# A change to a kernel

A Trainium2 kernel in raw Bass. Each change is traced through the code before it is run; then its result is given, and at the end why.

## The inputs

From the reference program:

~~~python
kernel_name = 'mk_xattn_ffn_d2_seqx_r4_b0ce83'
~~~

The reference program's inputs, by name, type and shape:

~~~text
x: float32 [16, 128, 256]
ctx_768: float32 [16, 128, 192]
L0_xattn_ln1_g: float32 [256]
L0_xattn_ln1_b: float32 [256]
L0_xattn_ln2_g: float32 [192]
L0_xattn_ln2_b: float32 [192]
L0_xattn_Wq: float32 [256, 256]
L0_xattn_bq: float32 [256]
L0_xattn_Wk: float32 [192, 256]
L0_xattn_bk: float32 [256]
L0_xattn_Wv: float32 [192, 256]
L0_xattn_bv: float32 [256]
L0_xattn_Wo: float32 [256, 256]
L0_xattn_bo: float32 [256]
L0_ffn_slot_init: float32 [64, 256]
L0_ffn_slot_scale: float32 [64, 1]
L0_ffn_w1: float32 [128, 512]
L0_ffn_b1: float32 [128]
L0_ffn_w2: float32 [64, 128]
L0_ffn_b2: float32 [64]
L0_ffn_gru_wih: float32 [768, 256]
L0_ffn_gru_whh: float32 [768, 256]
L0_ffn_gru_bih: float32 [768]
L0_ffn_gru_bhh: float32 [768]
L0_ffn_wv: float32 [256, 256]
L0_ffn_bv: float32 [256]
L0_ffn_wo: float32 [256, 256]
L0_ffn_bo: float32 [256]
L0_ffn_tau: float32 [1]
L1_xattn_Wq: float32 [256, 256]
L1_xattn_bq: float32 [256]
L1_xattn_Wk: float32 [192, 256]
L1_xattn_bk: float32 [256]
L1_xattn_Wv: float32 [192, 256]
L1_xattn_bv: float32 [256]
L1_xattn_W1: float32 [256, 512]
L1_xattn_b1: float32 [512]
L1_xattn_W2: float32 [512, 256]
L1_xattn_b2: float32 [256]
L1_ffn_gate_w: float32 [8, 256]
L1_ffn_w13_weight: float32 [8, 1024, 256]
L1_ffn_w2_weight: float32 [8, 256, 512]
~~~

## The kernel

This version passes the check below. Parts that the changes do not touch are left out, as marked.

~~~python
from contextlib import ExitStack
import numpy as np
import concourse.bass as bass
from concourse import mybir
F32 = mybir.dt.float32
ALU = mybir.AluOpType
ACT = mybir.ActivationFunctionType
AXX = mybir.AxisListType.X
P = 128
B, S, D = 16, 128, 256
DC = 192
KD = D // P
GB = 4
GT = GB * S
NG = B // GB
NSLOT, TOPK = 64, 8
NH, HD = 16, 16
HT8 = P // HD
H1 = 2 * D
NE, INTER = 8, 512
NGRP, NPICK = 4, 2
ROW = D + NE
NT = B * S * NPICK // P + NE - 1
EPS = 1e-5
NEG = -3.0e38
def columns(parts):
    at, out = 0, {}
    for name, n in parts:
        out[name] = (at, n)
        at += n
    return out, at
KEEP, KEEP_N = columns([
    ("ident", P), ("ones", P), ("ones_half", 2 * 32), ("head_mask", HT8), ("half_mask", 2),
    ("ln1_g", KD), ("ln1_b", KD), ("ln2_g", KD), ("ln2_b", KD), ("bq", KD), ("bv", KD),
    ("b1", 1), ("bih", 6), ("bhh", 6), ("fbv", KD), ("abq", KD), ("abk", KD), ("ab1", H1 // P), ("row_next", 1), ("hole_row", 1),
    ("w1", 4 * P), ("w2", NSLOT), ("wih", KD * 3 * D), ("aWq", KD * D), ("aWk", KD * D), ("aWv", KD * D),
    ("aW1", KD * H1), ("aW2", H1 // P * D), ("gate", KD * NE),
    ("upper", P), ("col_no", P), ("before_group", NGRP * NGRP), ("before_expert", NE * NE), ("tile_start", B), ("tile_no", NT), ("tile_first", NT), ("expert_no", NE),
])
KEEP_A = KEEP["w1"][0]
FOLD, FOLD_N = columns([
    ("WqT", KD * D), ("WkT", KD * D), ("Wq", KD * D), ("Wo", KD * D), ("WvT", KD * D), ("Wv", KD * D),
    ("whh", KD * 3 * D), ("fwv", KD * D), ("fwoT", KD * D), ("slots", KD * NSLOT),
])
ROWS, ROWS_N = columns([
    ("bo", D), ("slot_scale", NSLOT), ("b2", NSLOT), ("tau", 1), ("fbo", D), ("abv", D), ("ab2", D),
])
def build(nc, x_d, ctx_d, ctxT_d, keep_d, fold_d, rows_d, experts_d, x3_d, xh_d, out_d):
    with ExitStack() as stack:
        def sb(name, shape, dt=F32):
            return stack.enter_context(nc.sbuf_tensor(name, shape, dt))
        def sem(name):
            return stack.enter_context(nc.semaphore(name))
        ps = stack.enter_context(nc.psum_tensor("ps", [P, 8, 512], F32))
        EXP_N = KD * 2 * INTER + INTER // P * D
        experts = sb("experts", [P, NE * EXP_N])
        carve_at = [NE // 2 * EXP_N]
        def carve(n):
            at = carve_at[0]
            carve_at[0] += n
            assert carve_at[0] <= NE * EXP_N
            return experts[:, at:at + n]
        keep = sb("keep", [P, KEEP_N])
        rows = sb("rows", [P, ROWS_N])
        ring = sb("ring", [P, 6 * 1024])
        def kept(name, t=1):
            at, n = KEEP[name]
            v = keep[:, at:at + n]
            return v.rearrange("p (t n) -> p t n", t=t) if t > 1 else v
        def fold(name, t=KD):
            at, n = FOLD[name]
            return ring[:, at:at + n].rearrange("p (t n) -> p t n", t=t)
        def row(name):
            at, n = ROWS[name]
            return rows[:, at:at + n]
# ... lines 76 to 92 left out
        a, b, c, d, e, f, XT0, X0, XH0 = (carve(1024) for _ in range(9))
        KT, Q1, YT = (carve(1024).rearrange("p (t n) -> p t n", t=KD) for _ in range(3))
        X0, XH0 = (v.rearrange("p (t n) -> p t n", t=GB) for v in (X0, XH0))
        X1, XH3, X4, XH4 = (sb(t, [P, GB, D]) for t in ("X1", "XH3", "X4", "XH4"))
        V1 = sb("V1", [P, GB, 2, D])
        spare_hf = sb("HF", [P, H1 // P * GT])
        spare_ot = sb("OT", [P, KD * GT])
        def split(v, t):
            return v.rearrange("p (t n) -> p t n", t=t)
        HF, OT, xT0 = split(spare_hf[:, :], H1 // P), split(spare_ot[:, :], KD), split(XT0, KD)
        xT1 = sb("xT1", [P, KD, GT])
        C = split(a[:, 0:GB * DC], GB)
        CH, CT, Q, V = split(b, GB), split(c, KD), split(d, KD), split(e, GB)
        PR, PT = split(f[:, 0:512], GB), split(f[:, 512:1024], GB)
        HT = f[:, 0:512]
        LG, LK, EX, MK = (split(a[:, 256 * n:256 * n + 256], GB) for n in range(4))
        AL, RW = split(b[:, 0:256], GB), b[:, 256:512]
        AT = b[:, 512:1024].rearrange("p (h o n) -> p h o n", h=2, o=2)
        GI, NN = split(c[:, 0:512], KD), split(c[:, 512:1024], KD)
        RZ = split(d, 2)
        DF, SN = split(e[:, 0:512], KD), split(e[:, 512:1024], KD)
        SV = split(f[:, 512:1024], 2)
        KB = [split(ring[:, 1024 * n:1024 * n + 1024], HT8) for n in range(2)]
        PP = [split(ring[:, 1024 * n:1024 * n + 1024], HT8) for n in range(2, 4)]
        PQ = [split(ring[:, 1024 * n:1024 * n + 1024], HT8) for n in range(4, 6)]
# ... lines 118 to 129 left out
        PICKS = NPICK * B
# ... lines 131 to 147 left out
        blank = sb("blank", [P, ROW])
# ... lines 149 to 152 left out
        row_in, row_out = ([sb(f"{t}{u}", [P, 1], mybir.dt.int32) for u in range(2)] for t in ("row_in", "row_out"))
        at = KEEP["wih"][0]
        assert KEEP["aW2"][0] + KEEP["aW2"][1] - at >= 2 * (ROW + D + 2 * INTER)
        XI = [keep[:, at + ROW * n:at + ROW * (n + 1)] for n in range(2)]
        at += 2 * ROW
        XIT = [keep[:, at + D * n:at + D * n + D].rearrange("p (k n) -> p k n", k=KD) for n in range(2)]
        at += 2 * D
        HA = [keep[:, at + INTER * n:at + INTER * n + INTER] for n in range(2)]
        HAT = [keep[:, at + INTER * n:at + INTER * n + INTER].rearrange("p (k n) -> p k n", k=INTER // P) for n in range(2, 4)]
        YO = [spare_ot[:, D * n:D * n + D] for n in range(2)]
        keep_in, fold_in, rows_in = sem("keep_in"), sem("fold_in"), sem("rows_in")
        keep_in2 = sem("keep_in2")
        x_in, c_in, y_in, stored = (sem(t) for t in ("x_in", "c_in", "y_in", "stored"))
        names = ("xh ch ch_pad xT_ps xT cT_ps cT q_ps q v_ps v s_ps nm p pT_ps pT o_ps "
                 "xh2 xT2_ps xT2 h_ps h lg_ps top ex al aT_ps aT si_ps gi gx_ps rz rz_act n_pre n_act sn sv_ps sv fo_ps x2 "
                 "xh3 xb xT3_ps xT3 k_ps k v1_ps v1 q1_ps q1 f_ps f y_ps xh4 xT4_ps xT4 gl_ps gl "
                 "kb sc_ps sub exp pt_ps pt ot_ps ot")
        names += "".join(f" var_{m} rs_{m}" for m in norms)
        s = {n: sem("s_" + n) for n in names.split()}
        fold_ps, fold_ok = sem("fold_ps"), sem("fold_ok")
        v1_zero, half_set = sem("v1_zero"), sem("half_set")
        blank_set, hot_ok, placed = sem("blank_set"), sem("hot_ok"), sem("placed")
        early_in, late_in = ([sem(f"expert_in{n}") for n in range(h * NE // 2, (h + 1) * NE // 2)] for h in range(2))
        weights_ok, weights_in, asked = sem("weights_ok"), sem("weights_in"), sem("asked")
        g_diff, g_exp, picks, counted, routed = (sem(t) for t in ("g_diff", "g_exp", "picks", "counted", "routed"))
        xi_in = [sem(f"xi_in{u}") for u in range(2)]
        xt_ps, xt, gu_ps, silu, act_ok, ha_ps, ha, y_ps, y_ok, picked_ok, no_ok, turns, added = (
            sem("e_" + t) for t in ("xt_ps", "xt", "gu_ps", "silu", "act_ok", "ha_ps", "ha", "y_ps", "y_ok", "picked_ok", "no_ok", "turns", "added"))
        out_done = sem("out_done")
        x_g = x_d.rearrange("(g b) p d -> g p b d", b=GB)
        c_g = ctx_d.rearrange("(g b) p d -> g p b d", b=GB)
        x3_g, xh_g = (t.rearrange("(g b) p d -> g p b d", b=GB)
                       for t in (v[0:B * S, 0:D].rearrange("(b p) d -> b p d", b=B) for v in (x3_d, xh_d)))
        LAST, UNITS = NG - 1, 2 * GB
        AHEAD = 4
        XT_PS, Y_PS = ps[:, 4, 0:D], [ps[:, 5 + u, 0:D] for u in range(2)]
        def tiles_of(eng, step):
            with eng.Fori(0, (NT - 3) // 2) as m:
                step(2 * m + 1, 1, m)
                step(2 * m + 2, 0, m + 1)
        def bank(k):
            return ps[:, k, :]
        def attend_bank(u):
            return 7 if u < UNITS - 1 else 3
        def halves(k):
            return ps[:, k:k + 2, :].rearrange("p t (h n) -> p (t h) n", h=2)
        block = stack.enter_context(nc.Block())
        @block.sync
        def _(sp):
            def rows_of(m, first=False):
                if not first:
                    sp.wait_ge(s["x2"], m)
                sp.dma_start(X0, x_g[m]).then_inc(x_in, 16)
                sp.dma_start(C, c_g[m]).then_inc(c_in, 16)
            def context_of(m, first=False):
                if not first:
                    sp.wait_ge(s["v1_ps"], m)
                sp.dma_start(YT, ctxT_d[m]).then_inc(y_in, 16)
            def store(n):
                sp.wait_ge(s["xh4"], n + 1)
                sp.dma_start(x3_g[n], X4[:, :, :]).then_inc(stored, 16)
                sp.dma_start(xh_g[n], XH4[:, :, :]).then_inc(stored, 16)
            rows_of(0, first=True)
            sp.dma_start(keep[:, 0:KEEP_A], keep_d[:, 0:KEEP_A]).then_inc(keep_in, 16)
            sp.dma_start(ring[:, 0:FOLD_N], fold_d).then_inc(fold_in, 16)
            sp.dma_start(rows[:, :], rows_d.partition_broadcast(P)).then_inc(rows_in, 16)
            sp.dma_start(keep[:, KEEP_A:KEEP_N], keep_d[:, KEEP_A:KEEP_N]).then_inc(keep_in2, 16)
            context_of(0, first=True)
            for n in range(NE // 2):
                sp.dma_start(experts[:, n * EXP_N:(n + 1) * EXP_N], experts_d[n]).then_inc(early_in[n], 16)
            with sp.Fori(0, LAST) as n:
                rows_of(n + 1)
                context_of(n + 1)
                store(n)
            sp.wait_ge(s["x2"], NG)
            for n in range(NE // 2):
                if n == NE // 2 - 1:
                    sp.wait_ge(s["sc_ps"], UNITS * NG)
                sp.dma_start(experts[:, (NE // 2 + n) * EXP_N:(NE // 2 + n + 1) * EXP_N], experts_d[NE // 2 + n]).then_inc(late_in[n], 16)
            store(LAST)
            sp.wait_ge(weights_ok, 1)
            sp.dma_start(xh_d[0:B * S, D:ROW].rearrange("(b p) e -> p b e", b=B), prob).then_inc(weights_in, 16)
            sp.wait_ge(added, 16 * NT)
            sp.dma_start(out_d.rearrange("(g b) p d -> g (b p d)", g=B), x3_d[0:B * S, :].rearrange("(g p) d -> g (p d)", g=B)).then_inc(out_done, 16)
            sp.wait_ge(out_done, 16)
        @block.gpsimd
        def _(pool):
            def root(n, name):
                pool.wait_ge(s["var_" + name], n + 1)
                pool.tensor_tensor(var[name][:, :], var[name][:, :], minus_half[:, :], ALU.pow).then_inc(s["rs_" + name], 1)
            def roots_in(m):
                root(m, "xh")
                pool.memset(CH[:, :, DC:D], 0.0).then_inc(s["ch_pad"], 1)
                root(m, "ch")
            def spread_keys(n, u):
                bb, t = u // 2, u % 2
                if u == 0:
                    pool.wait_ge(s["k"], n + 1)
                if u >= 2:
                    pool.wait_ge(s["sc_ps"], UNITS * n + u - 1)
                pool.tensor_tensor(KB[u % 2], KT[:, t, bb * S:(bb + 1) * S].unsqueeze(1).broadcast_to([P, HT8, S]),
                                   kept("head_mask").unsqueeze(2).broadcast_to([P, HT8, S]), ALU.mult).then_inc(s["kb"], 1)
            def add_bias(n):
                pool.wait_ge(s["xh3"], n + 1)
                pool.tensor_tensor(X1[:, :, :], X1[:, :, :],
                                   row("ab2").unsqueeze(1).broadcast_to([P, GB, D]), ALU.add).then_inc(s["xb"], 1)
            pool.memset(minus_half[:, :], -0.5).then_inc(half_set, 1)
            pool.wait_ge(half_set, 1)
            pool.memset(blank[:, :], 0.0).then_inc(blank_set, 1)
            roots_in(0)
            pool.memset(V1[:, :, :, :], 0.0).then_inc(v1_zero, 1)
            pool.wait_ge(rows_in, 16)
            root(0, "xh2")
            root(0, "xh3")
            with pool.Fori(0, LAST) as n:
                spread_keys(n, 0)
                roots_in(n + 1)
                for u in range(1, 6):
                    spread_keys(n, u)
                root(n + 1, "xh2")
                spread_keys(n, 6)
                spread_keys(n, 7)
                add_bias(n)
                root(n, "xh4")
                root(n + 1, "xh3")
            for u in range(UNITS):
                spread_keys(LAST, u)
            add_bias(LAST)
            root(LAST, "xh4")
            def fetch(t, u):
                if not isinstance(t, int) or t >= 2:
                    pool.wait_ge(picked_ok, t - 1)
                    pool.wait_ge(xt_ps, t - 1)
                    pool.sem_inc(asked, 1)
                pool.indirect_dma_start(out=XI[u], out_offset=None, in_=xh_d,
                                        in_offset=bass.IndirectOffsetOnAxis(ap=row_in[u][:, 0:1], axis=0)).then_inc(xi_in[u], 16)
            def add(t, u):
                pool.wait_ge(y_ok, t + 3)
                if not isinstance(t, int) or t:
                    pool.wait_ge(added, 16 * t)
                pool.wait_ge(no_ok, t + 1)
                pool.sem_inc(turns, 1)
                pool.indirect_dma_start(out=x3_d, out_offset=bass.IndirectOffsetOnAxis(ap=row_out[u][:, 0:1], axis=0),
                                        in_=YO[u], in_offset=None, compute_op=ALU.add).then_inc(added, 16)
            pool.wait_ge(stored, 32 * (NG + 1))
            pool.wait_ge(weights_in, 16)
            pool.wait_ge(routed, 1)
            for t in range(AHEAD + 1):
                fetch(t, t % 2)
            add(0, 0)
            with pool.Fori(0, (NT - 1 - AHEAD) // 2) as m:
                for t, u in ((2 * m + AHEAD + 1, 1), (2 * m + AHEAD + 2, 0)):
                    fetch(t, u)
# ... lines 306 to 309 left out
        def _(act):
            def rows_turned(m):
                act.wait_ge(s["xT_ps"], m + 1)
                act.copy(xT0, ps[:, 0:2, :]).then_inc(s["xT"], 1)
            def context_turned(m):
                act.wait_ge(s["cT_ps"], m + 1)
                act.copy(CT[:, 0, :], bank(2))
                act.copy(CT[:, 1, :], bank(7)).then_inc(s["cT"], 1)
            def query(m):
                act.wait_ge(s["q_ps"], m + 1)
                for t in range(KD):
                    ins = act.activation(Q[:, t, :], bank(1 + t), ACT.Identity, bias=q_col[:, t:t + 1], scale=kept("ln2_g")[:, t:t + 1])
                ins.then_inc(s["q"], 1)
            def exp_scores(m):
                act.wait_ge(s["nm"], m + 1)
                for t in range(GB):
                    ins = act.activation(PR[:, t, :], bank(2)[:, t * S:(t + 1) * S], ACT.Exp, bias=nm[:, t:t + 1],
                                         scale=float(D) ** -0.5, accum_out=sm[:, t:t + 1])
                ins.then_inc(s["p"], 1)
            def probs_turned(m):
                act.wait_ge(s["pT_ps"], m + 1)
                act.copy(PT, split(bank(2), GB)).then_inc(s["pT"], 1)
            def rows2_turned(m):
                act.wait_ge(s["xT2_ps"], m + 1)
                act.copy(xT0[:, 0, :], bank(2))
                act.copy(xT0[:, 1, :], bank(0)).then_inc(s["xT2"], 1)
            def hidden(m):
                act.wait_ge(s["h_ps"], m + 1)
                act.activation(HT, bank(1), ACT.Gelu, bias=b1_col[:, 0:1], scale=1.0).then_inc(s["h"], 1)
            def exp_logits(m):
                act.wait_ge(s["top"], m + 1)
                for t in range(GB):
                    ins = act.activation(EX[:, t, :], LG[:, t, :], ACT.Exp, bias=nm[:, t:t + 1], scale=inv_tau[:, 0:1])
                ins.then_inc(s["ex"], 1)
            def shares_turned(m):
                act.wait_ge(s["aT_ps"], m + 1)
                for o in range(2):
                    ins = act.activation(AT[:, :, o, :], bank(0)[:, 0:2 * P].rearrange("p (h n) -> p h n", h=2),
                                         ACT.Copy, scale=kept("half_mask")[:, o:o + 1])
                ins.then_inc(s["aT"], 1)
            def gates(m):
                act.wait_ge(s["rz"], m + 1)
                act.activation(RZ, RZ, ACT.Sigmoid).then_inc(s["rz_act"], 1)
            def candidate(m):
                act.wait_ge(s["n_pre"], m + 1)
                for t in range(KD):
                    ins = act.activation(NN[:, t, :], NN[:, t, :], ACT.Tanh, bias=kept("bih")[:, 4 + t:5 + t], scale=1.0)
                ins.then_inc(s["n_act"], 1)
            def key(n):
                act.wait_ge(s["k_ps"], n + 1)
                for k in range(KD):
                    ins = act.activation(KT[:, k, :], bank(5 + k), ACT.Identity, bias=kept("abk")[:, k:k + 1], scale=1.0)
                ins.then_inc(s["k"], 1)
            def rows3_turned(n):
                act.wait_ge(s["xT3_ps"], n + 1)
                act.copy(xT1[:, :, :], ps[:, 3:5, :]).then_inc(s["xT3"], 1)
            def query1(n):
                act.wait_ge(s["q1_ps"], n + 1)
                for t in range(KD):
                    ins = act.activation(Q1[:, t, :], bank(3 + t), ACT.Identity, bias=kept("abq")[:, t:t + 1], scale=1.0)
                ins.then_inc(s["q1"], 1)
            def exp1(n, u):
                act.wait_ge(s["sub"], UNITS * n + u + 1)
                act.activation(PP[u % 2], PP[u % 2], ACT.Exp, scale=float(HD) ** -0.5).then_inc(s["exp"], 1)
            def probs1_turned(n, u):
                act.wait_ge(s["pt_ps"], UNITS * n + u + 1)
                if u >= 2:
                    act.wait_ge(s["ot_ps"], UNITS * n + u - 1)
                act.copy(PQ[u % 2], ps[:, 5:7, :].rearrange("p t (h n) -> p (t h) n", h=4)).then_inc(s["pt"], 1)
            def hidden1(n):
                for m in range(H1 // P):
                    act.wait_ge(s["f_ps"], H1 // P * n + m + 1)
                    ins = act.activation(HF[:, m, :], bank(3 + m), ACT.Relu, bias=kept("ab1")[:, m:m + 1], scale=1.0)
                ins.then_inc(s["f"], 1)
            def rows4_turned(n):
                act.wait_ge(s["xT4_ps"], n + 1)
                act.copy(xT1[:, :, :], ps[:, 3:5, :]).then_inc(s["xT4"], 1)
            act.wait_ge(keep_in, 16)
            rows_turned(0)
            context_turned(0)
            act.wait_ge(blank_set, 1)
            act.dma_start(x3_d[B * S:B * S + P, :], blank[:, 0:D]).then_inc(stored, 16)
            act.dma_start(xh_d[B * S:B * S + P, :], blank[:, :]).then_inc(stored, 16)
            act.wait_ge(fold_ok, 2)
            query(0)
            exp_scores(0)
            probs_turned(0)
            act.wait_ge(keep_in2, 16)
            key(0)
            rows2_turned(0)
            hidden(0)
            exp_logits(0)
            shares_turned(0)
            gates(0)
            candidate(0)
            with act.Fori(0, LAST) as n:
                rows3_turned(n)
                query1(n)
                rows_turned(n + 1)
                context_turned(n + 1)
                exp1(n, 0)
                query(n + 1)
                probs1_turned(n, 0)
                exp1(n, 1)
                exp_scores(n + 1)
                probs1_turned(n, 1)
# ... lines 416 to 425 left out
                exp1(n, 7)
                exp_logits(n + 1)
                probs1_turned(n, 7)
                hidden1(n)
                shares_turned(n + 1)
                gates(n + 1)
                candidate(n + 1)
                key(n + 1)
                rows4_turned(n)
            rows3_turned(LAST)
            query1(LAST)
            for u in range(UNITS):
                exp1(LAST, u)
                probs1_turned(LAST, u)
            hidden1(LAST)
            rows4_turned(LAST)
            act.sem_inc(turns, 1)
            act.sem_inc(y_ok, 2)
            act.wait_ge(g_diff, 1)
            act.activation(prob, prob, ACT.Exp).then_inc(g_exp, 1)
            def turned(t, u):
                act.wait_ge(xt_ps, t + 1)
                act.copy(XIT[u], XT_PS.rearrange("p (k n) -> p k n", k=KD)).then_inc(xt, 1)
            def gate(t, u):
                act.wait_ge(gu_ps, t + 1)
                act.activation(HA[u], ps[:, 2 * u, :], ACT.Silu).then_inc(silu, 1)
            def answer(t, u):
                act.wait_ge(y_ps, t + 1)
                act.wait_ge(turns, t + 1)
                act.copy(YO[u], Y_PS[u]).then_inc(y_ok, 1)
            def step(t, u, half):
                turned(t + 2, u)
                gate(t + 1, 1 - u)
                answer(t - 1, 1 - u)
# ... lines 460 to 469 left out
        def _(pe):
            def mm(out, pairs):
                for k, (w, m) in enumerate(pairs):
                    ins = pe.matmul(out, w, m, start=(k == 0), stop=(k == len(pairs) - 1))
                return ins
            def turn(out, t):
                return pe.transpose(out, t, ident)
            def turn_rows(src, banks):
                for k, o in enumerate(banks):
                    for t in range(GB):
                        ins = turn(bank(o)[:, t * S:(t + 1) * S], src[:, t, k * P:(k + 1) * P])
                return ins
            def turn_x(m):
                pe.wait_ge(s["xh"], m + 1)
                turn_rows(XH0, (0, 1)).then_inc(s["xT_ps"], 1)
            def turn_context(m):
                pe.wait_ge(s["ch"], m + 1)
                pe.wait_ge(s["ch_pad"], m + 1)
                turn_rows(CH, (2, 7)).then_inc(s["cT_ps"], 1)
            def query(m):
                pe.wait_ge(s["xT"], m + 1)
                pe.wait_ge(s["cT"], m + 1)
                for h in range(KD):
                    ins = mm(bank(1 + h), [(qk[:, k, h * P:(h + 1) * P], xT0[:, k, :]) for k in range(KD)])
                ins.then_inc(s["q_ps"], 1)
            def value(m):
                pe.wait_ge(s["q"], m + 1)
                for t in range(GB):
                    ins = mm(halves(0)[:, t, :], [(CT[:, k, t * S:(t + 1) * S], vo[:, k, :]) for k in range(KD)])
                ins.then_inc(s["v_ps"], 1)
            def score(m):
                pe.wait_ge(s["q"], m + 1)
                for t in range(GB):
                    tok = slice(t * S, (t + 1) * S)
                    ins = mm(bank(2)[:, tok], [(Q[:, k, tok], CT[:, k, tok]) for k in range(KD)])
                ins.then_inc(s["s_ps"], 1)
            def turn_probs(m):
                pe.wait_ge(s["p"], m + 1)
                for t in range(GB):
                    ins = turn(bank(2)[:, t * S:(t + 1) * S], PR[:, t, :])
                ins.then_inc(s["pT_ps"], 1)
            def attend(m):
                pe.wait_ge(s["pT"], m + 1)
                pe.wait_ge(s["v"], m + 1)
                for t in range(GB):
                    ins = mm(halves(0)[:, t, :], [(PT[:, t, :], V[:, t, :])])
                ins.then_inc(s["o_ps"], 1)
            def turn_x2(m):
                pe.wait_ge(s["xh2"], m + 1)
                turn_rows(XH0, (2, 0)).then_inc(s["xT2_ps"], 1)
            def hidden(m):
                pe.wait_ge(s["xT2"], m + 1)
                mm(bank(1), [(w1[:, k, :], xT0[:, k, :]) for k in range(KD)]).then_inc(s["h_ps"], 1)
            def logits(m):
                pe.wait_ge(s["h"], m + 1)
                for t in range(GB):
                    ins = mm(bank(2)[:, t * NSLOT:(t + 1) * NSLOT], [(HT[:, t * S:(t + 1) * S], kept("w2"))])
                ins.then_inc(s["lg_ps"], 1)
# ... lines 528 to 537 left out
            def gates(m):
                pe.wait_ge(s["aT"], m + 1)
                pe.wait_ge(s["gi"], m + 1)
                for g, o in enumerate((0, 2, 1)):
                    for h in range(KD):
                        at = (g * KD + h) * P
                        ins = mm(bank(o)[:, h * 256:(h + 1) * 256], [(kept("wih", KD)[:, k, at:at + P], GI[:, k, :]) for k in range(KD)])
                ins.then_inc(s["gx_ps"], 1)
            def slot_values(m):
                pe.wait_ge(s["sn"], m + 1)
                for h in range(2):
                    ins = mm(bank(0)[:, h * D:(h + 1) * D], [(SN[:, k, h * P:(h + 1) * P], fvo[:, k, :]) for k in range(KD)])
                ins.then_inc(s["sv_ps"], 1)
            def slot_outputs(m):
                pe.wait_ge(s["sv"], m + 1)
                for t in range(GB):
                    ins = mm(halves(1)[:, t, :], [(AT[:, t // 2, t % 2, :], SV[:, t // 2, :])])
                ins.then_inc(s["fo_ps"], 1)
            def key(n):
                pe.wait_ge(y_in, 16 * (n + 1))
                for h in range(KD):
                    ins = mm(bank(5 + h), [(kept("aWk", KD)[:, k, h * P:(h + 1) * P], YT[:, k, :]) for k in range(KD)])
                ins.then_inc(s["k_ps"], 1)
            def turn_x3(n):
                pe.wait_ge(s["xh3"], n + 1)
                turn_rows(XH3, (3, 4)).then_inc(s["xT3_ps"], 1)
            def value1(n):
                pe.wait_ge(s["k"], n + 1)
                for t in range(GB):
                    ins = mm(halves(5)[:, t, :], [(YT[:, k, t * S:(t + 1) * S], kept("aWv", KD)[:, k, :]) for k in range(KD)])
                ins.then_inc(s["v1_ps"], 1)
            def query1(n):
                pe.wait_ge(s["xT3"], n + 1)
                for h in range(KD):
                    ins = mm(bank(3 + h), [(kept("aWq", KD)[:, k, h * P:(h + 1) * P], xT1[:, k, :]) for k in range(KD)])
                ins.then_inc(s["q1_ps"], 1)
            def score1(n, u, at=3, ahead=1):
                bb, t = u // 2, u % 2
                pe.wait_ge(s["kb"], UNITS * n + u + 1)
                if u >= ahead:
                    pe.wait_ge(s["sub"], UNITS * n + u + 1 - ahead)
                elif not u:
                    pe.wait_ge(s["q1"], n + 1)
                for h in range(2):
                    ins = mm(bank(at + h), [(Q1[:, t, bb * S:(bb + 1) * S], KB[u % 2][:, 4 * h:4 * h + 4, :].rearrange("p h n -> p (h n)"))])
                ins.then_inc(s["sc_ps"], 1)
            def turn_probs1(n, u):
                pe.wait_ge(s["exp"], UNITS * n + u + 1)
                if u:
                    pe.wait_ge(s["pt"], UNITS * n + u)
                else:
                    pe.wait_ge(s["v1"], n + 1)
                for h in range(HT8):
                    ins = turn(ps[:, 5 + h // 4, h % 4 * S:(h % 4 + 1) * S], PP[u % 2][:, h, :])
                ins.then_inc(s["pt_ps"], 1)
            def attend1(n, u):
                bb, t = u // 2, u % 2
                pe.wait_ge(s["pt"], UNITS * n + u + 1)
                if 0 < u < UNITS - 1:
                    pe.wait_ge(s["ot"], UNITS * n + u)
                for st in range(4):
                    out = ps[32 * st:32 * st + 32, attend_bank(u), :]
                    mm(out[:, 0:S], [(V1[:, bb, o, 32 * (4 * t + st):32 * (4 * t + st) + 32], PQ[u % 2][:, 2 * st + o, :]) for o in range(2)])
                    ins = mm(out[:, S:2 * S], [(kept("ones_half", 2)[:, o, :], PQ[u % 2][:, 2 * st + o, :]) for o in range(2)])
                ins.then_inc(s["ot_ps"], 1)
            def hidden1(n):
                pe.wait_ge(s["ot"], UNITS * (n + 1))
                for m in range(H1 // P):
                    mm(bank(3 + m), [(kept("aW1", KD)[:, k, m * P:(m + 1) * P], OT[:, k, :]) for k in range(KD)]).then_inc(s["f_ps"], 1)
            def outputs1(n, half):
                if not half:
                    pe.wait_ge(s["f"], n + 1)
                for t in (2 * half, 2 * half + 1):
                    ins = mm(halves(3)[:, t, :], [(HF[:, k, t * S:(t + 1) * S], kept("aW2", H1 // P)[:, k, :]) for k in range(H1 // P)])
                if half:
                    ins.then_inc(s["y_ps"], 1)
            def turn_x4(n):
                pe.wait_ge(s["xh4"], n + 1)
                turn_rows(XH4, (3, 4)).then_inc(s["xT4_ps"], 1)
            def gate_logits(n):
                pe.wait_ge(s["xT4"], n + 1)
                for t in range(GB):
                    ins = mm(bank(7)[:, t * NE:(t + 1) * NE], [(xT1[:, k, t * S:(t + 1) * S], kept("gate", KD)[:, k, :]) for k in range(KD)])
                ins.then_inc(s["gl_ps"], 1)
            w1 = kept("w1", 4)
# ... lines 623 to 648 left out
            turn_probs(0)
            attend(0)
            pe.wait_ge(fold_ok, 3)
            key(0)
            turn_x2(0)
            hidden(0)
            logits(0)
            value1(0)
            slot_inputs(0)
            gates(0)
            slot_values(0)
            slot_outputs(0)
            with pe.Fori(0, LAST) as n:
                turn_x3(n)
                query1(n)
                turn_x(n + 1)
                turn_context(n + 1)
                score1(n, 0)
                query(n + 1)
                score1(n, 1)
                value(n + 1)
                score(n + 1)
                turn_probs1(n, 0)
                score1(n, 2)
                turn_probs1(n, 1)
                attend1(n, 0)
                turn_probs(n + 1)
                score1(n, 3)
                turn_probs1(n, 2)
                attend1(n, 1)
                attend(n + 1)
                score1(n, 4)
                turn_probs1(n, 3)
                attend1(n, 2)
                score1(n, 5)
                turn_probs1(n, 4)
                attend1(n, 3)
                turn_x2(n + 1)
                score1(n, 6)
                turn_probs1(n, 5)
                attend1(n, 4)
                hidden(n + 1)
                score1(n, 7)
                logits(n + 1)
                turn_probs1(n, 6)
                attend1(n, 5)
                turn_probs1(n, 7)
# ... lines 696 to 698 left out
                slot_inputs(n + 1)
                outputs1(n, 0)
                gates(n + 1)
                outputs1(n, 1)
                key(n + 1)
                slot_values(n + 1)
                slot_outputs(n + 1)
                value1(n + 1)
                turn_x4(n)
                gate_logits(n)
            turn_x3(LAST)
            query1(LAST)
            score1(LAST, 0, 3, 2)
            for u in range(UNITS):
                if u + 1 < UNITS:
                    score1(LAST, u + 1, 0 if u % 2 == 0 else 3, 2)
                turn_probs1(LAST, u)
                if u:
                    attend1(LAST, u - 1)
            attend1(LAST, UNITS - 1)
            hidden1(LAST)
            outputs1(LAST, 0)
# ... lines 721 to 751 left out
            def turn_act(t, u):
                pe.wait_ge(act_ok, t + 1)
                for k in range(INTER // P):
                    ins = turn(ps[:, 7, k * P:(k + 1) * P], HA[u][:, k * P:(k + 1) * P])
                ins.then_inc(ha_ps, 1)
# ... lines 757 to 764 left out
            def step(t, u, half):
                turn_in(t + 2, u, half + 1)
                gate_up(t + 1, 1 - u)
                down(t - 1, 1 - u)
                turn_act(t, u)
# ... lines 770 to 783 left out
        def _(dve):
            settle = dve.drain
            def spread_of(src, width, name, scale=1.0, eps=EPS):
                for t in range(GB):
                    dve.bn_stats(stat[name][:, t, :], src[:, t, 0:width])
                settle()
                for t in range(GB):
                    dve.bn_aggr(mv[name][:, t, :], stat[name][:, t, :])
                settle()
                dve.tensor_scalar(var[name][:, :], mv[name][:, :, 1], scale, eps, ALU.mult, ALU.add).then_inc(s["var_" + name], 1)
            def norm(n, src, out, width, name):
                dve.wait_ge(s["rs_" + name], n + 1)
                for t in range(GB):
                    ins = dve.tensor_scalar(out[:, t, 0:width], src[:, t, 0:width], mv[name][:, t, 0:1], var[name][:, t:t + 1],
                                            ALU.subtract, ALU.mult)
                ins.then_inc(s[name], 1)
            def norm_in(m):
                dve.wait_ge(x_in, 16 * (m + 1))
                spread_of(X0, D, "xh", 1.0 + EPS, EPS * EPS)
                dve.wait_ge(c_in, 16 * (m + 1))
                spread_of(C, DC, "ch")
                norm(m, X0, XH0, D, "xh")
                norm(m, C, CH, DC, "ch")
            def value(m):
                dve.wait_ge(s["v_ps"], m + 1)
                dve.tensor_tensor(V, halves(0), vo_row[:, :].unsqueeze(1).broadcast_to([P, GB, D]), ALU.add).then_inc(s["v"], 1)
            def most(m):
                dve.wait_ge(s["s_ps"], m + 1)
                dve.tensor_reduce(nm[:, :], split(bank(2), GB), AXX, ALU.max)
                settle()
                dve.tensor_scalar(nm[:, :], nm[:, :], -float(D) ** -0.5, None, ALU.mult).then_inc(s["nm"], 1)
            def over_sum(m):
                dve.wait_ge(s["p"], m + 1)
                dve.reciprocal(sm[:, :], sm[:, :])
                settle()
            def add_attention(m):
                dve.wait_ge(s["o_ps"], m + 1)
                for t in range(GB):
                    dve.scalar_tensor_tensor(X0[:, t, :], halves(0)[:, t, :], sm[:, t:t + 1], X0[:, t, :], ALU.mult, ALU.add)
# ... lines 823 to 851 left out
            def per_batch(v):
                return v.rearrange("p (t n) -> p t n", t=GB)
            def for_batches(v):
                return v.unsqueeze(1).broadcast_to([P, GB, NSLOT])
            def gates(m):
                dve.wait_ge(s["gx_ps"], m + 1)
                for g, o in enumerate((0, 2)):
                    for k in range(KD):
                        ins = dve.tensor_tensor(per_batch(RZ[:, g, k * 256:(k + 1) * 256]), per_batch(bank(o)[:, k * 256:(k + 1) * 256]),
                                                for_batches(gh[:, g * KD + k, :]), ALU.add)
                ins.then_inc(s["rz"], 1)
            def candidate(m):
                dve.wait_ge(s["rz_act"], m + 1)
                for k in range(KD):
                    dve.tensor_tensor(per_batch(NN[:, k, :]), per_batch(RZ[:, 0, k * 256:(k + 1) * 256]), for_batches(gh[:, 4 + k, :]), ALU.mult)
                settle()
                dve.tensor_tensor(NN, NN, split(bank(1), KD), ALU.add).then_inc(s["n_pre"], 1)
# ... lines 869 to 876 left out
            def slot_values(m):
                dve.wait_ge(s["sv_ps"], m + 1)
                dve.tensor_tensor(SV, split(bank(0), 2), fvo_row[:, :].unsqueeze(1).broadcast_to([P, 2, D]), ALU.add).then_inc(s["sv"], 1)
            def add_slots(m):
                dve.wait_ge(s["fo_ps"], m + 1)
                dve.tensor_tensor(X1[:, :, :], X0, halves(1), ALU.add).then_inc(s["x2"], 1)
            def value1(n):
                dve.wait_ge(s["v1_ps"], n + 1)
                dve.wait_ge(v1_zero, 1)
                for t in range(GB):
                    for o in range(2):
                        half = lambda v: v.rearrange("p (h n) -> p h n", n=32)[:, :, o * HD:(o + 1) * HD]
                        ins = dve.tensor_tensor(half(V1[:, t, o, :]), half(halves(5)[:, t, :]), half(row("abv")), ALU.add)
                ins.then_inc(s["v1"], 1)
            def shift(n, u, at=3):
                sc = ps[:, at:at + 2, :].rearrange("p t (h n) -> p (t h) n", h=4)
                dve.wait_ge(s["sc_ps"], UNITS * n + u + 1)
                dve.tensor_reduce(mx[u % 2][:, :], sc, AXX, ALU.max)
                settle()
                if u >= 2:
                    dve.wait_ge(s["pt_ps"], UNITS * n + u - 1)
                dve.tensor_tensor(PP[u % 2], sc, mx[u % 2][:, :].unsqueeze(2).broadcast_to([P, HT8, S]), ALU.subtract).then_inc(s["sub"], 1)
            def divide(n, u):
                bb, t = u // 2, u % 2
                dve.wait_ge(s["ot_ps"], UNITS * n + u + 1)
                o = attend_bank(u)
                dve.reciprocal(rc[u % 2][:, :], bank(o)[:, S:2 * S])
                settle()
                dve.tensor_tensor(OT[:, t, bb * S:(bb + 1) * S], bank(o)[:, 0:S], rc[u % 2][:, :], ALU.mult).then_inc(s["ot"], 1)
            def add_outputs(n):
                dve.wait_ge(s["xb"], n + 1)
                dve.wait_ge(stored, 32 * (n + 1))
                dve.wait_ge(s["y_ps"], n + 1)
                dve.tensor_tensor(X4[:, :, :], X1[:, :, :], halves(3), ALU.add)
            def gate_logits(n):
                dve.wait_ge(s["gl_ps"], n + 1)
                dve.tensor_copy(gl[:, bass.ds(n * GB, GB), :], split(bank(7)[:, 0:GB * NE], GB)).then_inc(s["gl"], 1)
            norm_in(0)
            dve.wait_ge(rows_in, 16)
# ... lines 916 to 969 left out
            add_slots(0)
            value1(0)
            settle()
            spread_of(X1, D, "xh3")
            norm(0, X1, XH3, D, "xh3")
            with dve.Fori(0, LAST) as n:
                norm_in(n + 1)
                shift(n, 0)
                shift(n, 1)
                value(n + 1)
                most(n + 1)
                shift(n, 2)
                divide(n, 0)
                over_sum(n + 1)
                shift(n, 3)
                divide(n, 1)
                shift(n, 4)
                add_attention(n + 1)
                divide(n, 2)
                settle()
                spread_of(X0, D, "xh2")
                shift(n, 5)
                norm(n + 1, X0, XH0, D, "xh2")
                divide(n, 3)
                shift(n, 6)
                divide(n, 4)
                shift(n, 7)
                top(n + 1)
                divide(n, 5)
                divide(n, 6)
                divide(n, 7)
                shares(n + 1)
                slot_inputs(n + 1)
                gates(n + 1)
                candidate(n + 1)
                new_slots(n + 1)
                add_outputs(n)
                slot_values(n + 1)
                settle()
                spread_of(X4, D, "xh4")
                add_slots(n + 1)
                settle()
                spread_of(X1, D, "xh3")
                norm(n, X4, XH4, D, "xh4")
                value1(n + 1)
                norm(n + 1, X1, XH3, D, "xh3")
                gate_logits(n)
            for u in range(UNITS):
                shift(LAST, u, 0 if u % 2 else 3)
                if u >= 2:
                    divide(LAST, u - 2)
            divide(LAST, UNITS - 2)
            divide(LAST, UNITS - 1)
            add_outputs(LAST)
            settle()
            spread_of(X4, D, "xh4")
            norm(LAST, X4, XH4, D, "xh4")
            gate_logits(LAST)
            settle()
            def over(v, n):
                return v.unsqueeze(2).broadcast_to([P, B, n])
            def ranks(v, n, before, out):
                one, two_ = (t[:, 0:B * n * n].rearrange("p (b e o) -> p b e o", b=B, e=n) for t in (cmp1, cmp2))
# ... lines 1033 to 1151 left out
            def gated(t, u):
                dve.wait_ge(silu, t + 1)
                dve.wait_ge(picked_ok, t + 1)
                dve.scalar_tensor_tensor(HA[u], HA[u], row_w[u][:, 0:1], ps[:, 2 * u + 1, :], ALU.mult, ALU.mult).then_inc(act_ok, 1)
            def turned(t, u):
                dve.wait_ge(ha_ps, t + 1)
                dve.tensor_copy(HAT[u], ps[:, 7, :].rearrange("p (k n) -> p k n", k=INTER // P)).then_inc(ha, 1)
            def number(t, u):
                dve.wait_ge(turns, t + 1)
                dve.tensor_copy(row_out[u][:, :], row_no[:, bass.ds(t, 1)]).then_inc(no_ok, 1)
            def step(t, u, half):
                pick(t + 2, u, half + 1)
                gated(t + 1, 1 - u)
                turned(t, u)
                number(t - 1, 1 - u)
# ... lines 1167 to 1178 left out
def packed(parts, width, arrays):
    out = np.zeros((P, width), np.float32)
    for name, (at, n) in parts.items():
        out[:, at:at + n] = np.reshape(arrays[name], (P, n))
    return out
def tiles(w):
    k = -(-w.shape[0] // P)
    full = np.zeros((k * P, w.shape[1]), w.dtype)
    full[:w.shape[0]] = w
    return full.reshape(k, P, w.shape[1]).transpose(1, 0, 2)
def wide(w, n):
    full = np.zeros((w.shape[0], n), w.dtype)
    full[:, :w.shape[1]] = w
    return full
def kernel(**inputs):
# ... lines 1194 to 1201 left out
    keep = packed(KEEP, KEEP_N, {
# ... lines 1203 to 1206 left out
        "aWq": tiles(L("Wq")), "aWk": tiles(L("Wk")), "aWv": tiles(L("Wv")), "aW1": tiles(L("W1")), "aW2": tiles(L("W2")),
        "gate": tiles(M("gate_w").T),
        "upper": np.triu(np.ones((P, P), np.float32), 1),
        "before_group": np.tile(np.tril(np.ones((NGRP, NGRP), np.float32), -1).reshape(1, -1), (P, 1)),
        "before_expert": np.tile(np.tril(np.ones((NE, NE), np.float32), -1).reshape(1, -1), (P, 1)),
        "tile_start": np.tile(P * np.arange(B, dtype=np.float32), (P, 1)), "tile_no": np.tile(np.arange(NT, dtype=np.float32), (P, 1)),
        "expert_no": np.tile(np.arange(NE, dtype=np.float32), (P, 1)),
        "col_no": np.tile(np.arange(P, dtype=np.float32), (P, 1)), "tile_first": np.tile(P * np.arange(NT, dtype=np.float32), (P, 1)),
# ... lines 1215 to 1225 left out
    for name, a in (("bo", A("bo")), ("slot_scale", Fn("slot_scale")), ("b2", Fn("b2")), ("tau", Fn("tau")),
                    ("fbo", Fn("bo")), ("abv", L("bv")), ("ab2", L("b2"))):
        at, n = ROWS[name]
        rows[at:at + n] = a.reshape(-1)
    ctx = v["ctx_768"]
    ctxT = tiles(ctx.reshape(B * S, DC).T).reshape(P, KD, NG, GT).transpose(2, 0, 1, 3)
    experts = np.concatenate([
        M("w13_weight").transpose(0, 2, 1).reshape(NE, KD, P, 2 * INTER).transpose(0, 2, 1, 3).reshape(NE, P, -1),
        M("w2_weight").transpose(0, 2, 1).reshape(NE, INTER // P, P, D).transpose(0, 2, 1, 3).reshape(NE, P, -1)], axis=2)
    arrays = {"x": v["x"], "ctx": ctx, "ctxT": ctxT, "keep": keep, "fold": fold, "rows": rows, "experts": experts}
    nc = bacc.Bacc("TRN2", target_bir_lowering=False, num_devices=1)
    args, feed = [], {}
    for name, a in arrays.items():
        a = np.ascontiguousarray(a)
        feed["in_" + name] = a
        args.append(nc.dram_tensor("in_" + name, a.shape, mybir.dt.from_np(a.dtype), kind="ExternalInput").ap())
    out = nc.dram_tensor("out_x", (B, S, D), F32, kind="ExternalOutput").ap()
    scratch = [nc.dram_tensor(name, shape, F32, kind="Internal").ap()
               for name, shape in (("rows3", (B * S + P, D)), ("normed3", (B * S + P, ROW)))]
    build(nc, *args, *scratch, out)
    r = run_bass_kernel_spmd(nc, [feed], core_ids=[0])
    return r.results[0]["out_x"]
~~~

## The check

Each version is built for the chip and then run in the instruction-level simulator with its race detector on. The run must end, and the outputs must be finite and agree with the reference within bounds. A version can fail by a data race, a semaphore race, a deadlock, NaN or inf, wrong values, a read of memory that it has not written, or a refusal by the build. The simulator fills memory that was never written with NaN and refuses most reads of bytes that still belong to an earlier tile.

## Change 1, to the kernel above

~~~diff
--- before.py
+++ after.py
@@ -45,7 +45,7 @@
 ROWS, ROWS_N = columns([
     ("bo", D), ("slot_scale", NSLOT), ("b2", NSLOT), ("tau", 1), ("fbo", D), ("abv", D), ("ab2", D),
 ])
-def build(nc, x_d, ctx_d, ctxT_d, keep_d, fold_d, rows_d, experts_d, x3_d, xh_d, out_d):
+def build(nc, x_d, ctx_d, ctxT_d, keep_d, fold_d, rows_d, experts_d, xh_d, out_d):
     with ExitStack() as stack:
         def sb(name, shape, dt=F32):
             return stack.enter_context(nc.sbuf_tensor(name, shape, dt))
@@ -178,11 +178,10 @@
         xi_in = [sem(f"xi_in{u}") for u in range(2)]
         xt_ps, xt, gu_ps, silu, act_ok, ha_ps, ha, y_ps, y_ok, picked_ok, no_ok, turns, added = (
             sem("e_" + t) for t in ("xt_ps", "xt", "gu_ps", "silu", "act_ok", "ha_ps", "ha", "y_ps", "y_ok", "picked_ok", "no_ok", "turns", "added"))
-        out_done = sem("out_done")
         x_g = x_d.rearrange("(g b) p d -> g p b d", b=GB)
         c_g = ctx_d.rearrange("(g b) p d -> g p b d", b=GB)
         x3_g, xh_g = (t.rearrange("(g b) p d -> g p b d", b=GB)
-                       for t in (v[0:B * S, 0:D].rearrange("(b p) d -> b p d", b=B) for v in (x3_d, xh_d)))
+                       for t in (v[0:B * S, 0:D].rearrange("(b p) d -> b p d", b=B) for v in (out_d, xh_d)))
         LAST, UNITS = NG - 1, 2 * GB
         AHEAD = 4
         XT_PS, Y_PS = ps[:, 4, 0:D], [ps[:, 5 + u, 0:D] for u in range(2)]
@@ -193,7 +192,7 @@
         def bank(k):
             return ps[:, k, :]
         def attend_bank(u):
-            return 7 if u < UNITS - 1 else 3
+            return 7 if u < UNITS - 1 else 0
         def halves(k):
             return ps[:, k:k + 2, :].rearrange("p t (h n) -> p (t h) n", h=2)
         block = stack.enter_context(nc.Block())
@@ -226,6 +225,8 @@
                 store(n)
             sp.wait_ge(s["x2"], NG)
             for n in range(NE // 2):
+                if n == NE // 2 - 2:
+                    sp.wait_ge(s["q1_ps"], NG)
                 if n == NE // 2 - 1:
                     sp.wait_ge(s["sc_ps"], UNITS * NG)
                 sp.dma_start(experts[:, (NE // 2 + n) * EXP_N:(NE // 2 + n + 1) * EXP_N], experts_d[NE // 2 + n]).then_inc(late_in[n], 16)
@@ -233,8 +234,6 @@
             sp.wait_ge(weights_ok, 1)
             sp.dma_start(xh_d[0:B * S, D:ROW].rearrange("(b p) e -> p b e", b=B), prob).then_inc(weights_in, 16)
             sp.wait_ge(added, 16 * NT)
-            sp.dma_start(out_d.rearrange("(g b) p d -> g (b p d)", g=B), x3_d[0:B * S, :].rearrange("(g p) d -> g (p d)", g=B)).then_inc(out_done, 16)
-            sp.wait_ge(out_done, 16)
         @block.gpsimd
         def _(pool):
             def root(n, name):
@@ -267,9 +266,10 @@
             with pool.Fori(0, LAST) as n:
                 spread_keys(n, 0)
                 roots_in(n + 1)
-                for u in range(1, 6):
+                for u in range(1, 5):
                     spread_keys(n, u)
                 root(n + 1, "xh2")
+                spread_keys(n, 5)
                 spread_keys(n, 6)
                 spread_keys(n, 7)
                 add_bias(n)
@@ -292,7 +292,7 @@
                     pool.wait_ge(added, 16 * t)
                 pool.wait_ge(no_ok, t + 1)
                 pool.sem_inc(turns, 1)
-                pool.indirect_dma_start(out=x3_d, out_offset=bass.IndirectOffsetOnAxis(ap=row_out[u][:, 0:1], axis=0),
+                pool.indirect_dma_start(out=out_d, out_offset=bass.IndirectOffsetOnAxis(ap=row_out[u][:, 0:1], axis=0),
                                         in_=YO[u], in_offset=None, compute_op=ALU.add).then_inc(added, 16)
             pool.wait_ge(stored, 32 * (NG + 1))
             pool.wait_ge(weights_in, 16)
@@ -362,7 +362,7 @@
                 ins.then_inc(s["k"], 1)
             def rows3_turned(n):
                 act.wait_ge(s["xT3_ps"], n + 1)
-                act.copy(xT1[:, :, :], ps[:, 3:5, :]).then_inc(s["xT3"], 1)
+                act.copy(xT0, ps[:, 1:3, :]).then_inc(s["xT3"], 1)
             def query1(n):
                 act.wait_ge(s["q1_ps"], n + 1)
                 for t in range(KD):
@@ -388,7 +388,7 @@
             rows_turned(0)
             context_turned(0)
             act.wait_ge(blank_set, 1)
-            act.dma_start(x3_d[B * S:B * S + P, :], blank[:, 0:D]).then_inc(stored, 16)
+            act.dma_start(out_d[B * S:B * S + P, :], blank[:, 0:D]).then_inc(stored, 16)
             act.dma_start(xh_d[B * S:B * S + P, :], blank[:, :]).then_inc(stored, 16)
             act.wait_ge(fold_ok, 2)
             query(0)
@@ -402,8 +402,8 @@
             shares_turned(0)
             gates(0)
             candidate(0)
+            rows3_turned(0)
             with act.Fori(0, LAST) as n:
-                rows3_turned(n)
                 query1(n)
                 rows_turned(n + 1)
                 context_turned(n + 1)
@@ -432,7 +432,7 @@
                 candidate(n + 1)
                 key(n + 1)
                 rows4_turned(n)
-            rows3_turned(LAST)
+                rows3_turned(n + 1)
             query1(LAST)
             for u in range(UNITS):
                 exp1(LAST, u)
@@ -560,7 +560,7 @@
                 ins.then_inc(s["k_ps"], 1)
             def turn_x3(n):
                 pe.wait_ge(s["xh3"], n + 1)
-                turn_rows(XH3, (3, 4)).then_inc(s["xT3_ps"], 1)
+                turn_rows(XH3, (1, 2)).then_inc(s["xT3_ps"], 1)
             def value1(n):
                 pe.wait_ge(s["k"], n + 1)
                 for t in range(GB):
@@ -569,7 +569,7 @@
             def query1(n):
                 pe.wait_ge(s["xT3"], n + 1)
                 for h in range(KD):
-                    ins = mm(bank(3 + h), [(kept("aWq", KD)[:, k, h * P:(h + 1) * P], xT1[:, k, :]) for k in range(KD)])
+                    ins = mm(bank(3 + h), [(kept("aWq", KD)[:, k, h * P:(h + 1) * P], xT0[:, k, :]) for k in range(KD)])
                 ins.then_inc(s["q1_ps"], 1)
             def score1(n, u, at=3, ahead=1):
                 bb, t = u // 2, u % 2
@@ -601,9 +601,12 @@
                     ins = mm(out[:, S:2 * S], [(kept("ones_half", 2)[:, o, :], PQ[u % 2][:, 2 * st + o, :]) for o in range(2)])
                 ins.then_inc(s["ot_ps"], 1)
             def hidden1(n):
-                pe.wait_ge(s["ot"], UNITS * (n + 1))
-                for m in range(H1 // P):
-                    mm(bank(3 + m), [(kept("aW1", KD)[:, k, m * P:(m + 1) * P], OT[:, k, :]) for k in range(KD)]).then_inc(s["f_ps"], 1)
+                for own in (slice(0, GT - S), slice(GT - S, GT)):
+                    pe.wait_ge(s["ot"], UNITS * (n + 1) - (0 if own.stop == GT else 2))
+                    for m in range(H1 // P):
+                        ins = mm(bank(3 + m)[:, own], [(kept("aW1", KD)[:, k, m * P:(m + 1) * P], OT[:, k, own]) for k in range(KD)])
+                        if own.stop == GT:
+                            ins.then_inc(s["f_ps"], 1)
             def outputs1(n, half):
                 if not half:
                     pe.wait_ge(s["f"], n + 1)
@@ -658,32 +661,32 @@
             gates(0)
             slot_values(0)
             slot_outputs(0)
+            turn_x3(0)
             with pe.Fori(0, LAST) as n:
-                turn_x3(n)
                 query1(n)
                 turn_x(n + 1)
                 turn_context(n + 1)
                 score1(n, 0)
                 query(n + 1)
                 score1(n, 1)
+                score(n + 1)
                 value(n + 1)
-                score(n + 1)
                 turn_probs1(n, 0)
                 score1(n, 2)
                 turn_probs1(n, 1)
                 attend1(n, 0)
                 turn_probs(n + 1)
                 score1(n, 3)
+                attend(n + 1)
                 turn_probs1(n, 2)
                 attend1(n, 1)
-                attend(n + 1)
                 score1(n, 4)
                 turn_probs1(n, 3)
                 attend1(n, 2)
                 score1(n, 5)
                 turn_probs1(n, 4)
+                turn_x2(n + 1)
                 attend1(n, 3)
-                turn_x2(n + 1)
                 score1(n, 6)
                 turn_probs1(n, 5)
                 attend1(n, 4)
@@ -705,8 +708,8 @@
                 slot_outputs(n + 1)
                 value1(n + 1)
                 turn_x4(n)
+                turn_x3(n + 1)
                 gate_logits(n)
-            turn_x3(LAST)
             query1(LAST)
             score1(LAST, 0, 3, 2)
             for u in range(UNITS):
@@ -976,20 +979,20 @@
                 norm_in(n + 1)
                 shift(n, 0)
                 shift(n, 1)
+                most(n + 1)
                 value(n + 1)
-                most(n + 1)
                 shift(n, 2)
                 divide(n, 0)
                 over_sum(n + 1)
                 shift(n, 3)
+                add_attention(n + 1)
                 divide(n, 1)
+                settle()
+                spread_of(X0, D, "xh2")
                 shift(n, 4)
-                add_attention(n + 1)
+                norm(n + 1, X0, XH0, D, "xh2")
                 divide(n, 2)
-                settle()
-                spread_of(X0, D, "xh2")
                 shift(n, 5)
-                norm(n + 1, X0, XH0, D, "xh2")
                 divide(n, 3)
                 shift(n, 6)
                 divide(n, 4)
@@ -1011,8 +1014,8 @@
                 settle()
                 spread_of(X1, D, "xh3")
                 norm(n, X4, XH4, D, "xh4")
+                norm(n + 1, X1, XH3, D, "xh3")
                 value1(n + 1)
-                norm(n + 1, X1, XH3, D, "xh3")
                 gate_logits(n)
             for u in range(UNITS):
                 shift(LAST, u, 0 if u % 2 else 3)
@@ -1239,9 +1242,9 @@
         a = np.ascontiguousarray(a)
         feed["in_" + name] = a
         args.append(nc.dram_tensor("in_" + name, a.shape, mybir.dt.from_np(a.dtype), kind="ExternalInput").ap())
-    out = nc.dram_tensor("out_x", (B, S, D), F32, kind="ExternalOutput").ap()
+    out = nc.dram_tensor("out_x", (B * S + P, D), F32, kind="ExternalOutput").ap()
     scratch = [nc.dram_tensor(name, shape, F32, kind="Internal").ap()
-               for name, shape in (("rows3", (B * S + P, D)), ("normed3", (B * S + P, ROW)))]
+               for name, shape in (("normed3", (B * S + P, ROW)),)]
     build(nc, *args, *scratch, out)
     r = run_bass_kernel_spmd(nc, [feed], core_ids=[0])
-    return r.results[0]["out_x"]
+    return r.results[0]["out_x"][:B * S].reshape(B, S, D)
~~~

### Trace

1. The diff in order.
   - `x3_d` leaves `build`. `x3_g`, the ACT blank store and the scatter-add now use `out_d`, of shape (B*S+P, D). The last copy and `out_done` go.
   - `attend_bank(7)` becomes bank 0 instead of 3.
   - The sync queue waits `q1_ps >= NG` before late expert 2.
   - Pool: `root(n+1,"xh2")` moves before `spread_keys(n,5)`.
   - `turn_x3` uses banks 1,2; its copy goes to `xT0`, and `query1` reads `xT0`. Both are peeled to the prologue and the loop end.
   - `hidden1` is split by columns 0:384 and 384:512.
   - PE: score/value swap, `attend` and `turn_x2` earlier.
   - DVE: most/value swap, `add_attention`, spread and norm of xh2 earlier, xh3 norm before `value1`.
   - Host: one scratch, output sliced.

2. Arguments. `args` holds seven inputs, `scratch` one, then `out`. The signature has x, ctx, ctxT, keep, fold, rows, experts, xh, out: nine for nine. The one-element tuple has its trailing comma. `[:B*S].reshape(B,S,D)` takes 2048 rows, and no printed line still names `x3_d` or `out_done`.

3. Is every row of `out_d` written before the add? Stores give rows 0..2047 in four groups, and `blank` gives 2048..2175. `stored` reaches 32 + 4*32 = 160, and Pool waits `32 * (NG + 1)` = 160. Adds are chained by `pool.wait_ge(added, 16 * t)`. The Trainium skill's DMA page requires a completion wait between an accumulate and another access of the same bytes; these waits supply it. NT = 32+7 = 39, and the sync queue ends on `added >= 16 * NT`, so the last add has landed. The spare rows start at zero and are now part of the raw output; rows fetched from the zero rows of `xh_d` keep them finite.

4. Can late expert loads hit `xT0`? EXP_N = 2048+1024 = 3072. Relative to the late half, a..f are 0..6143 (loads 0,1), XT0 6144..7167, X0 to 8191, XH0 to 9215 (load 2), and KT,Q1,YT fill load 3. `rows3_turned(LAST)` writes xT0 and `query1(LAST)` reads it after x2 = 4, so the old wait would be too weak. Load n = 2 now waits `q1_ps >= 4`, incremented by the last matmul that reads xT0. PE itself waited on `xT3`, so the ACT write is ordered too. Nothing before that q1_ps depends on `store(LAST)`, since DVE needs `stored >= 128` for `add_outputs(LAST)`, given by blanks and stores 0..2.

5. xT0 within the loop. Before writing it, `rows3_turned(n+1)` follows ACT `hidden(n+1)`, which waited h_ps, so PE's last xT0 reader is done. Then ACT `query1(n)` waits q1_ps before `rows_turned(n+1)` overwrites it. First trip: `rows3_turned(0)` follows `hidden(0)`. Last: four xT3 increments (one prologue, three loop), and `query1(LAST)` waits 4. xT1 now holds xT4 only; PE `gate_logits(n)` precedes `turn_x4(n+1)`, whose count ACT awaits.

6. Banks 1,2 for `turn_x3`. The previous content is `slot_outputs` in halves(1). DVE `add_slots` reads it before xh3 is incremented, and PE waits xh3. The next writers are `turn_x`, `turn_context` and the final `score1(LAST,1,0,2)`, all after `query1`, which waits xT3, hence after ACT's read of `ps[:, 1:3, :]`. Banks 3,4 at `query1(n)`: `rows4_turned(n-1)` read them, and `gate_logits(n-1)` waited xT4. Closed.

7. Does bank 0 collide for u=7? In the loop, `turn_x2` put data in bank 0; ACT reads it and raises xT2, and `hidden(n+1)` waits for that before the later `attend1(n,7)`. Its call sits in the unseen lines 696-698. DVE `divide(n,7)` reads bank 0, while hidden1's second half waits ot = 8(n+1), before `slot_inputs` can write anything. In the last group score 7 uses banks 0,1; `turn_probs1(LAST,7)` waited exp 32, which follows sub 32, so the shift has finished reading. The following bank-0 writes come after hidden1's ot wait of 32.

8. Split `hidden1`. n=0: first wait 6, meaning divides 0..5, bb 0..2, columns 0..383. The second wait is 8, columns 384..511. For LAST the waits are 30 and 32. Could the second `start` destroy the first columns? Per the Trainium skill's PSUM page, it clears written-bits, not data, and the first groups are complete. Meanwhile DVE reads banks 7 and 0 while PE writes 3..6; OT writes are in columns 384.. only. `attend1(.,7)` waited pt 8, so banks 5,6 have been read, and scores in 3,4 have been shifted. f_ps still rises four per group, only on the second half, as ACT counts `H1 // P * n + m + 1`.

9. Score before value. Both wait q. Score writes bank 2, value 0,1; ACT has finished reading 1,2 at q and bank 0 at xT. DVE `most` then `value` matches PE order. Next `turn_probs` waits p, which follows nm, so all bank 2 readers are ordered.

10. `attend(n+1)` before `turn_probs1(n,2)`. It waits pT and v. Could ACT be blocked on pt_ps 3 first? ACT's order there is in unseen lines 416-425, so this cannot be settled by a printed line. Old PE order had `turn_probs(n+1)` before `score1(n,3)` and `turn_probs1(n,2)`; an ACT order with `probs_turned` before `probs1_turned(n,2)` works with both. Banks 0,1: DVE `value` has read them by v.

11. DVE around unit 3, n=0. `shift(0,3)` needs sc_ps 4 and pt_ps 2, both before `attend` on PE. `add_attention` needs o_ps, now earlier on PE. `divide(0,1)` needs attend1(0,1), whose wait is ot 1, already given. Between X0's write and bn_stats there is still `settle()`. sm was settled in `over_sum`. Then var_xh2 rises. `shift(0,4)` needs sc_ps 5: score1(0,4) needs kb 5 (Pool waits sc_ps 3) and sub 4. Pool then does root xh2 and afterwards `spread_keys(0,5)`, waiting sc_ps 4. `norm` waits only that root. No cycle.

12. `turn_x2` after `turn_probs1(n,4)`. xh2 needs shift 4 and the root, neither depending on attend1(n,3) or later PE work. Banks: 2 was read before pT; 0 was read by add_attention before xh2. `divide(0,2)` needs attend1(0,2), already issued with ot 2 from divide 1. `shift(0,5)` needs score1(0,5) (sub 5, kb 6) and pt_ps 4, all before turn_x2. `attend1(0,3)` waits ot 3 from divide 2. Earlier xT2_ps only helps ACT.

13. Loop end. DVE norms xh4 then xh3, then value1; PE has issued `value1(n+1)`, `turn_x4`, `turn_x3`, then `gate_logits`. Pool gives root xh4 then root xh3 with both vars already raised. ACT takes rows4 then rows3, as PE does. XH3's older readers are a trip back. X1 receives the bias only after xh3, once norm has read it. value1 still precedes the v1 wait of the next trip.

14. Weighing: no fault follows from printed lines. The riskiest new access is xT0 inside the region of late expert 2, closed by `sp.wait_ge(s["q1_ps"], NG)`. The remaining doubt is ACT's unseen order against the earlier `attend`; a misfit would hang. The forecast is that the version passes.

Verdict before the run: it passes the check (chance of passing: 87 in 100).

### Result

The version passed the check.

## Why change 1 passed

A near version failed with a data race:

~~~text
RaceCondition: Single-core race (core 0)
WRITE(experts) without proper synchronization with prior op WRITE(experts) that updates expert_in6 to 16, but this WRITE only waited on expert_in6 >= 0. The prior op is SDMA packets on HWDGE queue of SP (qSPDynamicHW) engines 0,1,2,3,4,5,6,7,8,9,10,11,12,13,14,15 (#28 on engine 0).
Prior Instruction I-99 :  SP DMACopy out=[dt.float32@experts_set+18432:[[24576, 128], [1, 3072]]] in=[dt.float32@in_experts_set+2359296:[[3072, 128], [1, 3072]]] queue=qSPDynamicHW mode=Copy oob_is_err=True cce_op=AluOpType.bypass single_packet=False ant_dge_precooked=True  update:S[expert_in6]+=16
[cut]
~~~

From that version to this one:

~~~diff
--- before.py
+++ after.py
@@ -226,4 +226,6 @@
             sp.wait_ge(s["x2"], NG)
             for n in range(NE // 2):
+                if n == NE // 2 - 2:
+                    sp.wait_ge(s["q1_ps"], NG)
                 if n == NE // 2 - 1:
                     sp.wait_ge(s["sc_ps"], UNITS * NG)
~~~

The easiest place to break is `xT0`, because `rows3_turned` now writes it and `query1` reads it. `carve` starts at 4 × 3072 = 12288, and six 1024-column buffers precede `XT0`, so it occupies columns 18432 to 19455 of `experts`. Late load n = 2 fills 18432 to 21503.

`sp.wait_ge(s["x2"], NG)` was enough while the last `query1` used `xT1`. It is too early now: `add_slots` raises x2 before `norm` raises xh3, and only then come `turn_x3`, ACT's copy and `query1(LAST)`.

`sp.wait_ge(s["q1_ps"], NG)` closes this. The fourth q1_ps increment is attached to the last matmul that reads `xT0`. Those matmuls waited on xT3, so ACT's write is ordered as well.

The near version lacks that wait. Its message names I-99, an SP DMA to `experts_set+18432` of 3072 columns that updates `expert_in6`. That is late load n = 2. A second WRITE(experts) had waited only on `expert_in6 >= 0`. The printed text does not name the second writer; it is likely ACT's `act.copy(xT0, ps[:, 1:3, :])` for the last group.

The deciding rule comes from the message and the code: a DMA over live columns needs a wait that follows their last writer and reader. Before the change, `xT1`, a separate tensor, protected this.

The trace in hindsight. Step 4 decided it. It placed `xT0` at relative columns 6144 to 7167, inside load 2, called the old x2 wait "too weak", and closed the risk with q1_ps >= 4. The near version's race at column 18432 = 12288 + 6144 confirms that.



Step 7 rests partly on left-out lines for the loop's `attend1(n,7)` call, and step 10 on the left-out ACT order. The pass settles step 10's open doubt in the simulator: the earlier `attend` does not hang against ACT's order. It likewise shows no reported conflict on bank 0 for unit 7. Neither settles anything about a chip.

To carry over. When a change moves a late intermediate into a buffer carved from a region that a later DMA refills, compute the column ranges and check that the DMA's wait follows the new last write and read, not the old ones.
